# Splitting the 125-partition loads of the graph layers into a 112-partition and a 13-partition DMA

A Trainium2 kernel in raw Bass, reviewed for correctness before it was run.

## The reference

~~~python
import numpy as np
import jax
import jax.numpy as jnp
def _softmax(x, axis=-1):
    return jax.nn.softmax(x, axis=axis)
def _gelu(x):
    return jax.nn.gelu(x, approximate=True)
def _silu(x):
    return jax.nn.silu(x)
def _sigmoid(x):
    return jax.nn.sigmoid(x)
def _layernorm(x, axis=-1, eps=1e-05):
    m = jnp.mean(x, axis=axis, keepdims=True)
    v = jnp.var(x, axis=axis, keepdims=True)
    return (x - m) / jnp.sqrt(v + eps)
def _scatter_add(tgt, idx, src, axis=0):
    return tgt.at[idx].add(src)
def _segment_sum(src, seg, n):
    return jax.ops.segment_sum(src, seg, n)
kernel_name = 'mk_gnn_ffn_d1_gnn_r8_36dc0c'
def setup_inputs(seed: int=0):
    np.random.seed(seed)
    _w = jnp.asarray
    def _rec_inputs():
        import jax
        import jax.numpy as jnp
        _gk = jax.random.key(seed)
        x = -0.0002117 + 1 * jax.random.normal(jax.random.fold_in(_gk, 1), (1250, 1024), jnp.float32)
        src = jax.random.randint(jax.random.fold_in(_gk, 2), (40000,), 0, 1250, jnp.int32)
        dst = jnp.minimum((1250 * jax.random.uniform(jax.random.fold_in(_gk, 3), (40000,)) ** 2.0).astype(jnp.int32), 9999)
        _o = jnp.argsort(dst, stable=True)
        src = src[_o]
        dst = dst[_o]
        return (x, src, dst)
    x, src, dst = _rec_inputs()
    def _L0_gnn_setup():
        import jax, jax.numpy as jnp
        import numpy as np
        N_NODES = 3125
        N_EDGES = 50000
        D = 1024
        def _sage_layer(h, edge_src, edge_dst, deg_inv, W_self, W_neigh, b):
            msg = h[edge_src]
            agg = jax.ops.segment_sum(msg, edge_dst, num_segments=h.shape[0])
            mean = agg * deg_inv[:, None]
            return h @ W_self + mean @ W_neigh + b
        key = jax.random.key(seed)
        ks = jax.random.split(key, 8)
        s = 1.0 / np.sqrt(D)
        return {'x': jax.random.normal(ks[0], (N_NODES, D), dtype=jnp.float32), 'edge_src': jax.random.randint(ks[1], (N_EDGES,), 0, N_NODES, dtype=jnp.int32), 'edge_dst': jax.random.randint(ks[2], (N_EDGES,), 0, N_NODES, dtype=jnp.int32), 'W_self0': jax.random.normal(ks[3], (D, D), dtype=jnp.float32) * s, 'W_neigh0': jax.random.normal(ks[4], (D, D), dtype=jnp.float32) * s, 'b0': jnp.zeros((D,), dtype=jnp.float32), 'W_self1': jax.random.normal(ks[5], (D, D), dtype=jnp.float32) * s, 'W_neigh1': jax.random.normal(ks[6], (D, D), dtype=jnp.float32) * s, 'b1': jnp.zeros((D,), dtype=jnp.float32)}
    _L0_gnn_all = _L0_gnn_setup()
    _L0_gnn_in = {k: v for k, v in _L0_gnn_all.items() if k in ('W_self0', 'W_neigh0', 'b0', 'W_self1', 'W_neigh1', 'b1')}
    del _L0_gnn_all
    def _L0_ffn_setup():
        import jax, jax.numpy as jnp
        import numpy as np
        import math
        BETA = 0.9
        THRESHOLD = 1.0
        NUM_STEPS = 5
        ALPHA = 2.0
        @jax.custom_vjp
        def spike_fn(u):
            return (u > 0).astype(u.dtype)
        def _spike_fwd(u):
            return (spike_fn(u), u)
        def _spike_bwd(u, g):
            s = jnp.pi / 2.0 * ALPHA * u
            return (g * (ALPHA / 2.0) / (1.0 + s * s),)
        spike_fn.defvjp(_spike_fwd, _spike_bwd)
        key = jax.random.key(seed)
        k1, k2, k3 = jax.random.split(key, 3)
        n_embd = 1024
        x = jax.random.normal(k1, (4, 256, n_embd), dtype=jnp.float32)
        W_fc = jax.random.normal(k2, (4 * n_embd, n_embd), dtype=jnp.float32) / math.sqrt(n_embd)
        W_proj = jax.random.normal(k3, (n_embd, 4 * n_embd), dtype=jnp.float32) / math.sqrt(4 * n_embd)
        return {'x': x, 'W_fc': W_fc, 'W_proj': W_proj}
    _L0_ffn_all = _L0_ffn_setup()
    _L0_ffn_in = {k: v for k, v in _L0_ffn_all.items() if k in ('W_fc', 'W_proj')}
    del _L0_ffn_all
    return {'x': x, 'src': src, 'dst': dst, 'L0_gnn_W_self0': _L0_gnn_in['W_self0'], 'L0_gnn_W_neigh0': _L0_gnn_in['W_neigh0'], 'L0_gnn_b0': _L0_gnn_in['b0'], 'L0_gnn_W_self1': _L0_gnn_in['W_self1'], 'L0_gnn_W_neigh1': _L0_gnn_in['W_neigh1'], 'L0_gnn_b1': _L0_gnn_in['b1'], 'L0_ffn_W_fc': _L0_ffn_in['W_fc'], 'L0_ffn_W_proj': _L0_ffn_in['W_proj']}
def reference(x, src, dst, L0_gnn_W_self0, L0_gnn_W_neigh0, L0_gnn_b0, L0_gnn_W_self1, L0_gnn_W_neigh1, L0_gnn_b1, L0_ffn_W_fc, L0_ffn_W_proj):
    import jax
    import jax.numpy as jnp
    def _L0_gnn_ref(x, edge_src, edge_dst, W_self0, W_neigh0, b0, W_self1, W_neigh1, b1):
        import jax, jax.numpy as jnp
        import numpy as np
        N_NODES = 3125
        N_EDGES = 50000
        D = 1024
        def _sage_layer(h, edge_src, edge_dst, deg_inv, W_self, W_neigh, b):
            msg = h[edge_src]
            agg = jax.ops.segment_sum(msg, edge_dst, num_segments=h.shape[0])
            mean = agg * deg_inv[:, None]
            return h @ W_self + mean @ W_neigh + b
        N = x.shape[0]
        deg = jax.ops.segment_sum(jnp.ones_like(edge_dst, dtype=x.dtype), edge_dst, num_segments=N)
        deg_inv = 1.0 / jnp.maximum(deg, 1.0)
        h = jax.nn.relu(_sage_layer(x, edge_src, edge_dst, deg_inv, W_self0, W_neigh0, b0))
        out = _sage_layer(h, edge_src, edge_dst, deg_inv, W_self1, W_neigh1, b1)
        return out
    def _L0_ffn_ref(x, W_fc, W_proj):
        import jax, jax.numpy as jnp
        import numpy as np
        import math
        BETA = 0.9
        THRESHOLD = 1.0
        NUM_STEPS = 5
        ALPHA = 2.0
        @jax.custom_vjp
        def spike_fn(u):
            return (u > 0).astype(u.dtype)
        def _spike_fwd(u):
            return (spike_fn(u), u)
        def _spike_bwd(u, g):
            s = jnp.pi / 2.0 * ALPHA * u
            return (g * (ALPHA / 2.0) / (1.0 + s * s),)
        spike_fn.defvjp(_spike_fwd, _spike_bwd)
        h = jnp.square(jax.nn.relu(jnp.einsum('bsd,fd->bsf', x, W_fc)))
        y = jnp.einsum('bsf,df->bsd', h, W_proj)
        def step(mem, _):
            reset = jax.lax.stop_gradient(spike_fn(mem - THRESHOLD))
            mem_new = BETA * mem + y - reset * THRESHOLD
            spk = spike_fn(mem_new - THRESHOLD)
            return (mem_new, spk)
        mem0 = jnp.zeros_like(y)
        _, spks = jax.lax.scan(step, mem0, None, length=NUM_STEPS)
        return jnp.sum(spks, axis=0) / NUM_STEPS
    x = x + _L0_gnn_ref(_layernorm(x, axis=-1), src, dst, L0_gnn_W_self0, L0_gnn_W_neigh0, L0_gnn_b0, L0_gnn_W_self1, L0_gnn_W_neigh1, L0_gnn_b1)
    x = x + _L0_ffn_ref(_layernorm(x, axis=-1)[None], L0_ffn_W_fc, L0_ffn_W_proj)[0]
    return x
_drawn_inputs = setup_inputs
def setup_inputs(seed=0):
    import zlib
    import numpy as np
    out = dict(_drawn_inputs(seed))
    spreads = {'L0_gnn_b0': (0.0, 0.1), 'L0_gnn_b1': (0.0, 0.1)}
    factors = {}
    for name, (base, spread) in spreads.items():
        noise = np.random.default_rng([zlib.crc32(name.encode()), seed]).standard_normal(out[name].shape)
        drawn = base * np.exp(spread * noise) if base else spread * noise
        out[name] = jnp.asarray(drawn.astype(out[name].dtype))
    for name, factor in factors.items():
        out[name] = (out[name] * factor).astype(out[name].dtype)
    return out
~~~

## The kernel before

This version passed the check below.

Parts that the change does not touch are left out, as marked.

~~~python
from contextlib import ExitStack
import concourse.bass as bass
from concourse import mybir
F32 = mybir.dt.float32
F32R = mybir.dt.float32r
BF16 = mybir.dt.bfloat16
F16 = mybir.dt.float16
I32 = mybir.dt.int32
ALU = mybir.AluOpType
ACT = mybir.ActivationFunctionType
AX = mybir.AxisListType
ds = bass.ds
NODES, D, F, EDGES = 1250, 1024, 4096, 40000
P = 125
TILES = NODES // P
KD = D // 128
CHUNKS = EDGES // P
GROUP = 4
GROUPS = CHUNKS // GROUP
HALF = 512
COUNT_COLS = ((0, 418), (418, 416), (834, 416))
HI, LO = 0, 1
EPS = 1e-5
LN_STEPS = 9
EXACT_COUNT = 4095.0
STEPS, BETA, THRESHOLD = 5, 0.9, 1.0
F_TILE = 128
F_TILES = F // F_TILE
BLOCK = 4
BLOCKS = F_TILES // BLOCK
GROUPS_OF_TILES = ((0, 6, ((0, 376), (376, 374))), (6, 4, ((0, 500),)))
Y_START = 16
ADDED = (2 * GROUPS_OF_TILES[0][1] * BLOCKS, 2 * GROUPS_OF_TILES[1][1] * (BLOCKS - 1))
LIF_STEPS = 3 * (STEPS - 1) + 2
SPIKE_SLOTS = 13
MEM_STEPS = 2 * (STEPS - 1)
PASSES = ((HI, HI), (HI, LO), (LO, HI))
def gnn_ffn(nc, x, dst_cols, src_cols, dst_rows, w_self0, w_neigh0, b0, w_self1, w_neigh1, b1,
            w_fc, w_proj, out):
    with ExitStack() as ctx:
        def sem(name):
            return ctx.enter_context(nc.semaphore(name))
        counts_dram = nc.dram_tensor("counts_dram", (TILES, P, NODES), F32, kind="Internal").ap()
        at_dram = nc.dram_tensor("at_dram", (TILES, P, TILES, 2, P), F32, kind="Internal").ap()
        xt_dram = [nc.dram_tensor(f"xt{l}_dram", (TILES, 128, 2, KD, P), F32, kind="Internal").ap()
                   for l in range(2)]
        x2_dram = [nc.dram_tensor(f"x2{g}_dram", (128, KD, 2, count * P), F32, kind="Internal").ap()
                   for g, (_, count, _) in enumerate(GROUPS_OF_TILES)]
        x1_dram = nc.dram_tensor("x1_dram", (NODES, D), F32, kind="Internal").ap()
# ... lines 50 to 84 left out
        at_tile_at = cursor[0]
        at_tile = put("at_tile", [P, TILES, 2, P], F32R)
        rows = [put(f"rows{j}", [P, D], F32) for j in range(4)]
        xt_out_at = cursor[0]
        xt_out = put("xt_out", [128, 2, KD, P], F32R)
        bias = put("bias", [P, D], F32)
        counts_back = at(at_tile_at, "counts_back", [P, 2, NODES], F32)
        turned = at(xt_out_at, "turned", [P, TILES, 2, P], F32R)
        graph_end = cursor[0]
# ... lines 94 to 159 left out
        bank = ctx.enter_context(nc.psum_tensor("bank", [128, 8, HALF], F32))
# ... lines 161 to 173 left out
        counts_stored = sem("counts_stored")
        counts_in = [sem(f"counts_in{j}") for j in range(2)]
        counts_turned = sem("counts_turned")
        turned_high = sem("turned_high")
# ... lines 178 to 191 left out
        x2_stored = sem("x2_stored")
        x_in = [sem(f"x_in{j}") for j in range(2)]
        ln_steps = [sem(f"ln_steps{l}") for l in range(2)]
        ln_std = [sem(f"ln_std{l}") for l in range(2)]
# ... lines 196 to 201 left out
        z_low = sem("z_low")
        at_in = sem("at_in")
        at_used = sem("at_used")
        bias_in = sem("bias_in")
        self_taken = sem("self_taken")
        x1_ready = sem("x1_ready")
        x1_stored = sem("x1_stored")
        x1_free = sem("x1_free")
        res_in = sem("res_in")
        res_used = sem("res_used")
        x2_in = [sem(f"x2_in{k}") for k in range(KD)]
# ... lines 213 to 230 left out
        signs = sem("signs")
        spikes_ready = sem("spikes_ready")
        spikes_counted = sem("spikes_counted")
        result_ready = sem("result_ready")
        out_stored = [sem(f"out_stored{g}") for g in range(2)]
        ROUNDS = ((0, 4), (4, 4), (8, 2))
        PAIRS = TILES // 2
        def range_registers(engine, name):
            return [engine.alloc_register(f"{name}_{end}{j}") for j in range(2) for end in ("first", "end")]
        def load_ranges(engine, registers, i):
            engine.load(registers, group_range[0:1, ds(4 * i, 4)])
            values = [bass.RuntimeValue.of_register_unchecked(register, min_val=end, max_val=GROUPS - 1 + end)
                      for register, end in zip(registers, (0, 1, 0, 1))]
            return values[0:2], values[2:4]
        LAST_HALVES = 2 * n1 // P
        MEM_STAGES = [[(half - late, step + late * MEM_STEPS // 2) for step in range(MEM_STEPS // 2) for late in (0, 1)
                       if 0 <= half - late < LAST_HALVES] for half in range(LAST_HALVES + 1)]
        MEM_ORDER = [entry for stage in MEM_STAGES for entry in stage]
        SPIKE_STAGES = [[(half, 0)] * (half < LAST_HALVES) + [(h, (step + 1) // 2) for h, step in stage if step % 2 == 1]
                        for half, stage in enumerate(MEM_STAGES)]
        SPIKE_ORDER = [entry for stage in SPIKE_STAGES for entry in stage]
        def mem_of(half, t):
            return (lif_a, lif_b)[t % 2][:, half % 2 * HALF:(half % 2 + 1) * HALF]
        def half_of(tiles, half):
            return tiles[:, half // 2, half % 2 * HALF:(half % 2 + 1) * HALF]
        def raw_w(k):
            return w_raw[:, k, :] if k < 2 else w_landing[:, k, LO, :]
        block = ctx.enter_context(nc.Block())
        @block.sync
        def _(sp):
            w_dram = [v.rearrange("(k p) n -> k p n", p=128) for v in (w_neigh0, w_self0, w_neigh1, w_self1)]
            x_tiles = x.rearrange("(t p) d -> t p d", p=P)
            def load_w(phase, k):
                if phase > 0:
                    if k < 2:
                        sp.wait_ge(w_low, KD * (phase - 1) + k + 1)
                    elif k < KD - 1:
                        sp.wait_ge(w_used, (KD - 1) * (TILES * phase - 1) + k + 1)
                    else:
                        sp.wait_ge(dense_done, 2 * TILES * phase)
                sp.dma_start(raw_w(k), w_dram[phase][k]).then_inc(w_in[k], 16)
            def load_xt(phase, n, j):
                sp.wait_ge(dense_done, 2 * (TILES * phase + n - 1))
                sp.dma_start(xt[j][:, :, :, :].bitcast(F32),
                             xt_dram[phase // 2][ds(n, 1)].rearrange("a p h k m -> (a p) h k m")).then_inc(xt_in[j], 16)
            sp.dma_start(dst_int[:, :], dst_rows).then_inc(rows_in, 16)
            sp.dma_start(edge_int[:, 0, :], src_cols).then_inc(edges_in, 16)
            sp.dma_start(edge_int[:, 1, :], dst_cols).then_inc(edges_in, 16)
            sp.dma_start(rows[0][:, :], x_tiles[0]).then_inc(x_in[0], 16)
            sp.dma_start(rows[1][:, :], x_tiles[1]).then_inc(x_in[1], 16)
            for k in range(KD):
                load_w(0, k)
            load_w(1, 0)
            load_w(1, 1)
            def load_counts(n, j):
                sp.wait_ge(counts_stored, 16 * (n + 1))
                if not isinstance(n, int) or n > 1:
                    sp.wait_ge(counts_turned, 3 * n - 3)
                sp.dma_start(counts_back[:, j, :], counts_dram[ds(n, 1)].rearrange("a p m -> (a p) m")).then_inc(counts_in[j], 16)
            def load_x(n, j):
                sp.wait_ge(row_ready[0], n - 1)
                sp.dma_start(rows[j][:, :], x_tiles[ds(n, 1)].rearrange("a p d -> (a p) d")).then_inc(x_in[j], 16)
            load_counts(0, 0)
            load_counts(1, 1)
            with sp.Fori(1, PAIRS) as i:
                for j in range(2):
                    load_x(2 * i + j, j)
                    load_counts(2 * i + j, j)
            def load_rest(phase, stored, need):
                sp.wait_ge(stored, need)
                load_xt(phase, 0, 0)
                for k in range(2, KD):
                    load_w(phase, k)
            for l in range(2):
                own = 2 * l + 1
                if l == 1:
                    load_rest(2, xt_stored[1], 16)
                    sp.wait_ge(xt_stored[1], 32)
                    load_xt(2, 1, 1)
                    load_w(own, 0)
                    load_w(own, 1)
                    with sp.Fori(1, PAIRS) as i:
                        for j in range(2):
                            sp.wait_ge(xt_stored[1], 16 * (2 * i + j + 1))
                            load_xt(2, 2 * i + j, j)
                load_rest(own, xt_stored[l], 16 * (TILES - 1))
                def load_at(n):
                    sp.wait_ge(at_used, TILES * l + n + 1)
                    sp.dma_start(at_tile[:, :, :, :].bitcast(F32),
                                 at_dram[ds(n, 1)].rearrange("a p s h m -> (a p) s h m")).then_inc(at_in, 16)
                def load_res(n):
                    sp.wait_ge(res_used, n + 1)
                    sp.dma_start(rows[0][:, :], x_tiles[ds(n, 1)].rearrange("a p d -> (a p) d")).then_inc(res_in, 16)
                if l == 0:
                    sp.wait_ge(counts_turned, 3 * TILES)
                load_at(0)
                sp.wait_ge(xt_stored[l], 16 * TILES)
                load_xt(own, 1, 1)
                if l == 0:
                    sp.wait_ge(at_stored, 16 * TILES)
                else:
                    sp.wait_ge(self_taken, TILES + 1)
                sp.dma_start(bias[:, :], (b0, b1)[l].partition_broadcast(P)).then_inc(bias_in, 16)
                if l == 0:
                    load_w(2, 0)
                    load_w(2, 1)
                else:
                    load_res(0)
                    load_res(1)
                with sp.Fori(1, PAIRS) as i:
                    for j in range(2):
                        load_xt(own, 2 * i + j, j)
                        load_at(2 * i + j - 1)
                        if l == 1:
                            load_res(2 * i + j)
                load_at(TILES - 1)
            def load_fc(m, q, f, after_first=True):
                if after_first:
                    sp.wait_ge(fc_low, m - 1)
                sp.dma_start(fc_raw[:, q, :, :], w_fc[ds(f, 1)].rearrange("a p k c -> (a p) k c")).then_inc(fc_in[q], 16)
            def load_pr(m, q, f, after_first=True):
                if after_first:
                    sp.wait_ge(pr_low, m - 1)
                sp.dma_start(pr_raw[:, q, :], w_proj[ds(f, 1)].rearrange("a p d -> (a p) d")).then_inc(pr_in[q], 16)
            sp.wait_ge(w_low, 4 * KD)
            sp.wait_ge(x2_stored, 32 * GROUPS_OF_TILES[0][1])
            for k in range(KD):
                last_w = ((k + 1) * 2 * n0 - 1) // (2 * D)
# ... lines 359 to 378 left out
        def _(pool):
# ... lines 380 to 406 left out
            with pool.Fori(0, PAIRS) as i:
                for j in range(2):
                    pool.wait_ge(counts_copied, 2 * i + j + 3)
                    pool.dma_start(counts_dram[ds(2 * i + j, 1)].rearrange("a p m -> (a p) m"),
                                   counts[:, j, :]).then_inc(counts_stored, 16)
                    pool.wait_ge(counts_stored, 16 * (2 * i + j + 1))
                    pool.sem_inc(counts_free, 1)
            def store_row(l, n, tile):
                pool.wait_ge(row_high[l], 2 * n + 2)
                pool.wait_ge(row_low[l], 2 * n + 4)
                pool.dma_start(xt_dram[l][ds(n, 1)].rearrange("a p h k m -> (a p) h k m"),
                               tile[:, :, :, :].bitcast(F32)).then_inc(xt_stored[l], 16)
            def free_row(l, n):
                pool.wait_ge(xt_stored[l], 16 * (n + 1))
                pool.sem_inc(row_free[l], 1)
            def store_first_pass(n, j):
                pool.wait_ge(turned_high, 3 * n + 3)
                pool.wait_ge(turned_low, 3 * n + 5)
                pool.dma_start(at_dram[ds(n, 1)].rearrange("a p s h m -> (a p) s h m"),
                               turned[:, :, :, :].bitcast(F32)).then_inc(at_stored, 16)
                free_row(0, n)
# ... lines 428 to 443 left out
            for g, (first, count, _) in enumerate(GROUPS_OF_TILES):
                with pool.Fori(first, first + count) as n:
                    pool.wait_ge(x1_ready, n + 1)
                    pool.dma_start(x1_dram.rearrange("(t p) d -> t p d", p=P)[ds(n, 1)].rearrange("a p d -> (a p) d"),
                                   rows[1][:, :]).then_inc(x1_stored, 16)
                    pool.wait_ge(x1_stored, 16 * (n + 1))
                    pool.sem_inc(x1_free, 1)
                    pool.wait_ge(row_high[2], 2 * n + 2)
                    pool.wait_ge(row_low[2], 2 * n + 4)
                    for h in (HI, LO):
                        pool.dma_start(x2_dram[g][:, :, h, ds((n - first) * P, P)],
                                       xt_out[:, h, :, :].bitcast(F32)).then_inc(x2_stored, 16)
                    pool.wait_ge(x2_stored, 32 * (n + 1))
# ... lines 457 to 471 left out
        def _(act):
# ... lines 473 to 482 left out
            def dst_one_hots(t, first, end):
                with act.Fori(first, end) as g:
                    for h, (q, last) in enumerate(((0, 1), (2, 2))):
                        act.wait_ge(dst_hot_ready[h], visit)
                        for c in range(q, last + 1):
                            ins = nc.scalar.activation(dist[:, c, :], iota[:, ds(t * P, P)], ACT.Square,
                                                       bias=minus_dst_f[:, ds(g * GROUP + c, 1)])
                        ins.then_inc(dist_ready[h], 1)
                        act.wait_ge(dist_ready[h], visit)
                        act.wait_ge(hot_used[last], visit)
                        nc.scalar.activation(dst_hot[:, q:last + 1, :], dist[:, q:last + 1, :],
                                             ACT.Relu, bias=1.0, scale=-1.0).then_inc(dst_hot_ready[h], 1)
                    act.reg_add(visit, visit, 1)
            def copy_counts(t, j):
                act.wait_ge(counts_summed, t + 1)
                act.wait_ge(counts_free, t + 1)
                for b, (c0, n) in enumerate(COUNT_COLS):
                    ins = nc.scalar.activation(counts[:, j, c0:c0 + n], bank[0:P, 3 * j + b, 0:n], ACT.Copy,
                                               accum_out=deg[:, ds(t, 1), b])
                ins.then_inc(counts_copied, 1)
            def standard_deviation(l, n, j):
                act.wait_ge(ln_steps[l], LN_STEPS * n + 4)
                nc.scalar.activation(std[:, j:j + 1], mean_var[:, j, 1:2], ACT.Sqrt,
                                     bias=eps_col[:, :]).then_inc(ln_std[l], 1)
            even, odd = load_ranges(act, registers, 0)
            dst_one_hots(0, *even)
# ... lines 509 to 539 left out
            def high_of_z(l, n, j):
                for q in range(2):
                    act.wait_ge(dense_done, 2 * (2 * TILES * l + n) + q + 1)
                    nc.scalar.activation(z[:, ds(n, 1), HI, q * HALF:(q + 1) * HALF],
                                         bank[0:P, 2 * j + q, :].unsqueeze(1), ACT.Copy).then_inc(z_high, 1)
            def high_of_w(phase):
# ... lines 546 to 636 left out
            for spike, (half, s) in enumerate(SPIKE_ORDER):
# ... lines 638 to 643 left out
                if spike >= 2:
                    act.wait_ge(spikes_ready, spike - 1)
                nc.scalar.activation(sign[:, spike % 2, :], source, ACT.Sign, bias=1.0, scale=-1.0).then_inc(signs, 1)
                if spike > 0:
                    spikes_from_signs(spike - 1)
            spikes_from_signs(len(SPIKE_ORDER) - 1)
        @block.vector
        def _(dve):
# ... lines 652 to 688 left out
            def src_one_hots(t, first, end):
                with dve.Fori(first, end) as g:
                    for q in range(GROUP):
                        dve.wait_ge(hot_used[q], visit)
                        if q == GROUP - 1:
                            nc.vector.tensor_scalar(dst_hot[:, q, :], iota[:, ds(t * P, P)],
                                                    dst_f[:, ds(g * GROUP + q, 1)], None, ALU.is_equal)
                        nc.vector.tensor_scalar(src_hot[:, q, :], iota[:, :], src_f[:, ds(g * GROUP + q, 1)],
                                                None, ALU.is_equal).then_inc(src_hot_ready[q], 1)
                    dve.reg_add(visit, visit, 1)
            def layer_norm(l, n, j, source, target):
                for q in range(2):
                    nc.vector.bn_stats(stats[:, j, q, :], source[:, q * HALF:(q + 1) * HALF]).then_inc(ln_steps[l], 1)
                dve.wait_ge(ln_steps[l], LN_STEPS * n + 2)
                nc.vector.memset(newton[:, j:j + 1], 0.0).then_inc(ln_steps[l], 1)
                nc.vector.bn_aggr(mean_var[:, j, :], stats[:, j, :, :]).then_inc(ln_steps[l], 1)
                dve.wait_ge(ln_std[l], n + 1)
                nc.vector.reciprocal(rstd[:, j:j + 1], std[:, j:j + 1]).then_inc(ln_steps[l], 1)
                nc.vector.tensor_scalar(newton[:, j:j + 1], mean_var[:, j, 1:2], EPS, None, ALU.add).then_inc(ln_steps[l], 1)
                dve.wait_ge(ln_steps[l], LN_STEPS * n + 6)
                nc.vector.scalar_tensor_tensor(out=newton[:, j:j + 1], in0=rstd[:, j:j + 1], scalar=rstd[:, j:j + 1],
                                               in1=newton[:, j:j + 1], op0=ALU.mult, op1=ALU.mult).then_inc(ln_steps[l], 1)
                dve.wait_ge(ln_steps[l], LN_STEPS * n + 7)
                nc.vector.tensor_scalar(newton[:, j:j + 1], newton[:, j:j + 1], -0.5, 1.5, ALU.mult, ALU.add).then_inc(ln_steps[l], 1)
                dve.wait_ge(ln_steps[l], LN_STEPS * n + 8)
                nc.vector.tensor_tensor(rstd[:, j:j + 1], rstd[:, j:j + 1], newton[:, j:j + 1], ALU.mult).then_inc(ln_steps[l], 1)
                dve.wait_ge(ln_steps[l], LN_STEPS * n + 9)
                nc.vector.tensor_scalar(target[:, :], source[:, :], mean_var[:, j, 0:1], rstd[:, j:j + 1],
                                        ALU.subtract, ALU.mult).then_inc(row_ready[2 * l], 1)
            def norm_x(n, j):
                if isinstance(n, int):
                    dve.wait_ge(x_in[j], 16 * (n // 2 + 1))
                else:
                    dve.wait_ge(x_in[j], 8 * (n - j) + 16)
                layer_norm(0, n, j, rows[j], rows[2 + j])
            def low_of_row(l, n, tile, relu=False):
                for q in range(2):
                    dve.wait_ge(row_high[l], 2 * n + q + 1)
                    source = bank[:, 6 + q, 0:4 * P].rearrange("p (k m) -> p k m", k=4)
                    high = tile[:, HI, 4 * q:4 * q + 4, :].bitcast(F32)
                    low = tile[:, LO, 4 * q:4 * q + 4, :]
                    if relu:
                        ins = nc.vector.scalar_tensor_tensor(out=low, in0=source, scalar=0.0, in1=high,
                                                             op0=ALU.max, op1=ALU.subtract)
                    else:
                        ins = nc.vector.tensor_tensor(low, source, high, ALU.subtract)
                    ins.then_inc(row_low[l], 1)
            def low_of_turned(n, j, r):
                s0, c = ROUNDS[r]
                dve.wait_ge(turned_high, 3 * n + r + 1)
                nc.vector.tensor_tensor(turned[:, s0:s0 + c, LO, :],
                                        bank[0:P, 4 + (3 * j + r) % 2, 0:c * P].rearrange("p (s m) -> p s m", s=c),
                                        turned[:, s0:s0 + c, HI, :].bitcast(F32), ALU.subtract).then_inc(turned_low, 1)
            def low_of_z(l, n, j):
                for q in range(2):
                    dve.wait_ge(z_high, 2 * TILES * l + 2 * n + q + 1)
                    nc.vector.tensor_tensor(z[:, ds(n, 1), LO, q * HALF:(q + 1) * HALF],
                                            bank[0:P, 2 * j + q, :].unsqueeze(1),
                                            z[:, ds(n, 1), HI, q * HALF:(q + 1) * HALF].bitcast(F32),
                                            ALU.subtract).then_inc(z_low, 1)
            def low_of_w(phase):
# ... lines 750 to 785 left out
            dve.wait_ge(deg_steps, 3)
            nc.vector.reciprocal(dinv[:, :], dinv[:, :]).then_inc(deg_steps, 1)
            dve.wait_ge(deg_turned, 1)
            nc.vector.tensor_reduce(many[:, :], bank[0:1, 3, 0:P], AX.X, ALU.max).then_inc(deg_steps, 1)
            dve.wait_ge(deg_steps, 5)
            nc.vector.tensor_scalar(many_int[:, :], many[:, :], EXACT_COUNT, None, ALU.is_gt).then_inc(many_ready, 1)
            with dve.Fori(0, PAIRS - 1) as i:
                first_pass(2 * i, 0)
                first_pass(2 * i + 1, 1)
            first_pass(TILES - 2, 0)
            first_pass(TILES - 1, 1)
            def low_of_fc(m, q):
                dve.wait_ge(fc_high, m + 1)
                nc.vector.tensor_tensor(fc_w[:, q, :, LO, :], fc_raw[:, q, :, :],
                                        fc_w[:, q, :, HI, :].bitcast(F32), ALU.subtract).then_inc(fc_low, 1)
            def take_self(l, n):
                dve.wait_ge(dense_done, 2 * (TILES * (2 * l + 1) + n + 1))
                if l == 1:
                    dve.wait_ge(x1_free, n + 1)
                if not isinstance(n, int) or n > 0:
                    dve.wait_ge(row_ready[l + 1], n)
                nc.vector.tensor_tensor(rows[1][:, :].rearrange("p (q c) -> p q c", q=2), bank[0:P, 0:2, :],
                                        bias[:, :].rearrange("p (q c) -> p q c", q=2), ALU.add).then_inc(self_taken, 1)
                if l == 1:
                    dve.wait_ge(self_taken, TILES + n + 2)
                    dve.wait_ge(res_in, 16 * (n + 1))
                    nc.vector.tensor_tensor(rows[1][:, :], rows[1][:, :], rows[0][:, :], ALU.add).then_inc(res_used, 1)
            def take_aggregate(l, n, j):
                dve.wait_ge(at_used, TILES * l + n + 2)
                dve.wait_ge((self_taken, res_used)[l], n + 2)
                target = rows[2 + j] if l == 0 else rows[1]
                ins = nc.vector.scalar_tensor_tensor(out=target[:, :].rearrange("p (q c) -> p q c", q=2),
                                                     in0=bank[0:P, 2:4, :], scalar=dinv[:, ds(n, 1)],
                                                     in1=rows[1][:, :].rearrange("p (q c) -> p q c", q=2),
                                                     op0=ALU.mult, op1=ALU.add)
                if l == 0:
                    ins.then_inc(row_ready[1], 1)
                else:
                    ins.then_inc(x1_ready, 1)
                    dve.wait_ge(x1_ready, n + 1)
                    layer_norm(1, n, j, rows[1], rows[2 + j])
            def tile_of_pass(l, n, j):
                take_self(l, n)
                low_of_row(l + 1, n - 1, xt_out, relu=(l == 0))
                if isinstance(n, int):
                    if l == 0:
                        low_of_w(2)
                    else:
                        low_of_fc(0, 0)
                take_aggregate(l, n, j)
            for l in range(2):
                if l == 1:
                    low_of_z(1, 0, 0)
                    low_of_row(1, TILES - 1, xt_out, relu=True)
                    low_of_z(1, 1, 1)
                    with dve.Fori(1, PAIRS - 1) as i:
                        low_of_z(1, 2 * i, 0)
                        low_of_z(1, 2 * i + 1, 1)
                    low_of_z(1, TILES - 2, 0)
                    low_of_w(3)
                    low_of_z(1, TILES - 1, 1)
                dve.wait_ge(bias_in, 16 * (l + 1))
                take_self(l, 0)
                take_aggregate(l, 0, 0)
                with dve.Fori(0, PAIRS - 1) as i:
                    tile_of_pass(l, 2 * i + 1, 1)
                    tile_of_pass(l, 2 * i + 2, 0)
                tile_of_pass(l, TILES - 1, 1)
            def low_of_pr(m, j):
                dve.wait_ge(pr_high, m + 1)
                nc.vector.tensor_tensor(pr_of(j)[:, LO, :], pr_raw[:, j % 2, :],
                                        pr_of(j)[:, HI, :].bitcast(F32), ALU.subtract).then_inc(pr_low, 1)
            def square_and_low(bank_index, slot, hid, c0, n):
                dve.wait_ge(hid_relu, bank_index + 3)
                dve.wait_ge(hid_low, bank_index + 1)
                nc.vector.tensor_tensor(square[:, slot, 0:n], relu[:, slot, 0:n], relu[:, slot, 0:n],
                                        ALU.mult).then_inc(hid_square, 1)
                dve.wait_ge(hid_square, bank_index + 1)
                dve.wait_ge(hid_high, bank_index + 1)
                nc.vector.tensor_tensor(hid[:, LO, c0:c0 + n], square[:, slot, 0:n],
                                        hid[:, HI, c0:c0 + n].bitcast(F32), ALU.subtract).then_inc(hid_low, 1)
            def lif_step(step, n):
                mem, drive, count = lif_a[:, :].unsqueeze(1), lif_b[:, :].unsqueeze(1), lif_c[:, :].unsqueeze(1)
                inp, x1_part = y0[:, ds(n, 1), :], x1_0[:, ds(n, 1), :]
                kind, s = (step - 1) % 3, (step - 1) // 3
                source = inp if s == 0 else mem
                dve.wait_ge(lif_steps, LIF_STEPS * n + step + 1)
# ... lines 873 to 969 left out
        def _(pe):
# ... lines 971 to 998 left out
                        ins.then_inc(hot_used[q], 1)
                    pe.reg_add(visit, visit, 1)
                    pe.reg_add(next_visit, next_visit, 1)
                for b, (c0, n) in enumerate(COUNT_COLS):
                    ins = nc.tensor.matmul(bank[0:P, 3 * j + b, 0:2], zero_w[:, :], iota[:, 0:2],
                                           start=False, stop=True)
                ins.then_inc(counts_summed, 1)
            with pe.Fori(0, PAIRS) as i:
                even, odd = load_ranges(pe, registers, i)
                sum_counts(2 * i, 0, *even)
                sum_counts(2 * i + 1, 1, *odd)
            pe.sem_inc(at_used, 1)
            def turn_row(l, n, j):
                pe.wait_ge(row_ready[l], n + 1)
                for q in range(2):
                    pe.wait_ge(row_low[l], 2 * n + q + 1)
                    for k in range(4):
                        c = (4 * q + k) * 128
                        ins = nc.tensor.transpose(bank[:, 6 + q, k * P:(k + 1) * P], rows[2 + j][:, c:c + 128],
                                                  ident[0:P, 0:P])
                    ins.then_inc(row_turned[l], 1)
            def turn_counts(n, j, r):
                s0, c = ROUNDS[r]
                if r == 0:
                    if isinstance(n, int):
                        pe.wait_ge(counts_in[j], 16 * (n // 2 + 1))
                    else:
                        pe.wait_ge(counts_in[j], 8 * (n - j) + 16)
                pe.wait_ge(turned_low, 3 * n + r + 1)
                for s in range(c):
                    ins = nc.tensor.transpose(bank[0:P, 4 + (3 * j + r) % 2, s * P:(s + 1) * P],
                                              counts_back[:, j, (s0 + s) * P:(s0 + s + 1) * P], ident[0:P, 0:P])
                ins.then_inc(counts_turned, 1)
            def dense(phase, n, j, first_bank, between=None):
                if phase > 0:
                    if isinstance(n, int):
                        pe.wait_ge(xt_in[j], 16 * (PAIRS * (phase - 1) + n // 2 + 1))
                    else:
                        pe.wait_ge(xt_in[j], 16 * (PAIRS * (phase - 1) + 1) + 8 * (n - j))
                for k in range(KD):
                    if k == KD // 2 and between is not None:
                        between()
                    if isinstance(n, int) and n == 0:
                        pe.wait_ge(w_low, KD * phase + k + 1)
                    for m, (a, b) in enumerate(PASSES):
                        for q in range(2):
                            ins = nc.tensor.matmul(bank[0:P, first_bank + q, :], xt[j][:, a, k, :],
                                                   w[:, k, b, q * HALF:(q + 1) * HALF],
                                                   start=(k == 0 and m == 0), stop=(k == KD - 1 and m == 2))
                            if k == KD - 1 and m == 2:
                                ins.then_inc(dense_done, 1)
                    if k < KD - 1:
                        ins.then_inc(w_used, 1)
            def z_of_tile(l, n, j, between=None):
                pe.wait_ge(z_low, 2 * TILES * l + 2 * n + 2)
                dense(2 * l, n, j, 2 * j, between)
            def first_pass(n, j):
                if not isinstance(n, int) or n + 1 < TILES:
                    turn_row(0, n + 1, 1 - j)
                turn_counts(n, j, 0)
                turn_counts(n, j, 1)
                pe.wait_ge(row_low[0], 2 * n + 4)
                z_of_tile(0, n, j, between=lambda: turn_counts(n, j, 2))
            turn_row(0, 0, 0)
            pe.wait_ge(deg_steps, 2)
            nc.tensor.transpose(bank[0:1, 3, 0:P], deg_max[:, :], ident[0:P, 0:P]).then_inc(deg_turned, 1)
            first_pass(0, 0)
            pe.wait_ge(many_ready, 1)
            big_counts = pe.value_load(many_int[0:1, 0:1], min_val=0, max_val=1)
            first_pass(1, 1)
            with pe.Fori(1, PAIRS - 1) as i:
                first_pass(2 * i, 0)
                first_pass(2 * i + 1, 1)
            first_pass(TILES - 2, 0)
            first_pass(TILES - 1, 1)
            def self_of_tile(l, n, j):
                pe.wait_ge(self_taken, TILES * l + n + 1)
                dense(2 * l + 1, n, j, 0)
            def aggregate(l, n):
                pe.wait_ge(at_in, 16 * (TILES * l + n + 1))
                if isinstance(n, int) and n == 0:
                    pe.wait_ge(z_low, 2 * TILES * (l + 1) + 4)
                else:
                    pe.wait_ge((row_ready[1], x1_ready)[l], n)
                def products(part, s):
                    for b in (HI, LO):
                        for q in range(2):
                            first = part == HI and s == 0 and b == HI
                            last = part == HI and s == TILES - 1 and b == LO
                            ins = nc.tensor.matmul(bank[0:P, 2 + q, :], at_tile[:, s, part, :],
                                                   z[:, s, b, q * HALF:(q + 1) * HALF], start=first, stop=last)
                    return ins
                for s in range(TILES - 1):
                    products(HI, s)
                with pe.If(big_counts):
                    for s in range(TILES):
                        products(LO, s)
                products(HI, TILES - 1).then_inc(at_used, 1)
            for l in range(2):
                if l == 1:
                    pe.wait_ge(self_taken, TILES + 1)
                    z_of_tile(1, 0, 0)
                    turn_row(1, TILES - 1, 1)
                    pe.wait_ge(row_ready[1], TILES)
                    z_of_tile(1, 1, 1)
# ... lines 1104 to 1191 left out
def kernel(x, src, dst, L0_gnn_W_self0, L0_gnn_W_neigh0, L0_gnn_b0, L0_gnn_W_self1, L0_gnn_W_neigh1, L0_gnn_b1,
# ... lines 1193 to 1198 left out
    arrays = {
# ... lines 1200 to 1202 left out
        "dst_rows": np.asarray(dst).reshape(GROUPS, GROUP * P),
        "w_self0": L0_gnn_W_self0, "w_neigh0": L0_gnn_W_neigh0, "b0": L0_gnn_b0,
        "w_self1": L0_gnn_W_self1, "w_neigh1": L0_gnn_W_neigh1, "b1": L0_gnn_b1,
        "w_fc": np.asarray(L0_ffn_W_fc).reshape(F_TILES, F_TILE, KD, 128).transpose(0, 3, 2, 1),
        "w_proj": np.asarray(L0_ffn_W_proj).T.reshape(F_TILES, F_TILE, D),
# ... lines 1208 to 1210 left out
    args = {name: nc.dram_tensor(name, a.shape, mybir.dt.from_np(a.dtype), kind="ExternalInput").ap()
            for name, a in arrays.items()}
    args["out"] = nc.dram_tensor("out", (NODES, D), F32, kind="ExternalOutput").ap()
# ... lines 1214 to 1217 left out
~~~

## The change

The graph layers work on tiles of 125 partitions, and 125 has no divisor above 5 within the engine limit of 16, so each such load runs on few DMA engines. The change issues every SBUF load of `x`, the counts, the aggregation tile, the residual rows and the bias as two DMAs over `ROW_PARTS`, 112 rows and then 13, so that 16 and 13 engines take part. Both DMAs of a tile raise the same semaphore, and each consumer's threshold is doubled to wait for both.

~~~diff
--- before.py
+++ after.py
@@ -252,8 +252,9 @@
         def mem_of(half, t):
             return (lif_a, lif_b)[t % 2][:, half % 2 * HALF:(half % 2 + 1) * HALF]
         def half_of(tiles, half):
             return tiles[:, half // 2, half % 2 * HALF:(half % 2 + 1) * HALF]
+        ROW_PARTS = ((0, 112), (112, P))
         def raw_w(k):
             return w_raw[:, k, :] if k < 2 else w_landing[:, k, LO, :]
         block = ctx.enter_context(nc.Block())
         @block.sync
@@ -275,22 +276,27 @@
                              xt_dram[phase // 2][ds(n, 1)].rearrange("a p h k m -> (a p) h k m")).then_inc(xt_in[j], 16)
             sp.dma_start(dst_int[:, :], dst_rows).then_inc(rows_in, 16)
             sp.dma_start(edge_int[:, 0, :], src_cols).then_inc(edges_in, 16)
             sp.dma_start(edge_int[:, 1, :], dst_cols).then_inc(edges_in, 16)
-            sp.dma_start(rows[0][:, :], x_tiles[0]).then_inc(x_in[0], 16)
-            sp.dma_start(rows[1][:, :], x_tiles[1]).then_inc(x_in[1], 16)
+            for j in range(2):
+                for a, b in ROW_PARTS:
+                    sp.dma_start(rows[j][a:b, :], x_tiles[j, a:b]).then_inc(x_in[j], 16)
             for k in range(KD):
                 load_w(0, k)
             load_w(1, 0)
             load_w(1, 1)
             def load_counts(n, j):
                 sp.wait_ge(counts_stored, 16 * (n + 1))
                 if not isinstance(n, int) or n > 1:
                     sp.wait_ge(counts_turned, 3 * n - 3)
-                sp.dma_start(counts_back[:, j, :], counts_dram[ds(n, 1)].rearrange("a p m -> (a p) m")).then_inc(counts_in[j], 16)
+                for a, b in ROW_PARTS:
+                    sp.dma_start(counts_back[a:b, j, :],
+                                 counts_dram[ds(n, 1), a:b].rearrange("a p m -> (a p) m")).then_inc(counts_in[j], 16)
             def load_x(n, j):
                 sp.wait_ge(row_ready[0], n - 1)
-                sp.dma_start(rows[j][:, :], x_tiles[ds(n, 1)].rearrange("a p d -> (a p) d")).then_inc(x_in[j], 16)
+                for a, b in ROW_PARTS:
+                    sp.dma_start(rows[j][a:b, :],
+                                 x_tiles[ds(n, 1), a:b].rearrange("a p d -> (a p) d")).then_inc(x_in[j], 16)
             load_counts(0, 0)
             load_counts(1, 1)
             with sp.Fori(1, PAIRS) as i:
                 for j in range(2):
@@ -315,13 +321,16 @@
                             load_xt(2, 2 * i + j, j)
                 load_rest(own, xt_stored[l], 16 * (TILES - 1))
                 def load_at(n):
                     sp.wait_ge(at_used, TILES * l + n + 1)
-                    sp.dma_start(at_tile[:, :, :, :].bitcast(F32),
-                                 at_dram[ds(n, 1)].rearrange("a p s h m -> (a p) s h m")).then_inc(at_in, 16)
+                    for a, b in ROW_PARTS:
+                        sp.dma_start(at_tile[a:b, :, :, :].bitcast(F32),
+                                     at_dram[ds(n, 1), a:b].rearrange("a p s h m -> (a p) s h m")).then_inc(at_in, 16)
                 def load_res(n):
                     sp.wait_ge(res_used, n + 1)
-                    sp.dma_start(rows[0][:, :], x_tiles[ds(n, 1)].rearrange("a p d -> (a p) d")).then_inc(res_in, 16)
+                    for a, b in ROW_PARTS:
+                        sp.dma_start(rows[0][a:b, :],
+                                     x_tiles[ds(n, 1), a:b].rearrange("a p d -> (a p) d")).then_inc(res_in, 16)
                 if l == 0:
                     sp.wait_ge(counts_turned, 3 * TILES)
                 load_at(0)
                 sp.wait_ge(xt_stored[l], 16 * TILES)
@@ -329,9 +338,10 @@
                 if l == 0:
                     sp.wait_ge(at_stored, 16 * TILES)
                 else:
                     sp.wait_ge(self_taken, TILES + 1)
-                sp.dma_start(bias[:, :], (b0, b1)[l].partition_broadcast(P)).then_inc(bias_in, 16)
+                for a, b in ROW_PARTS:
+                    sp.dma_start(bias[a:b, :], (b0, b1)[l].partition_broadcast(b - a)).then_inc(bias_in, 16)
                 if l == 0:
                     load_w(2, 0)
                     load_w(2, 1)
                 else:
@@ -716,11 +726,11 @@
                 nc.vector.tensor_scalar(target[:, :], source[:, :], mean_var[:, j, 0:1], rstd[:, j:j + 1],
                                         ALU.subtract, ALU.mult).then_inc(row_ready[2 * l], 1)
             def norm_x(n, j):
                 if isinstance(n, int):
-                    dve.wait_ge(x_in[j], 16 * (n // 2 + 1))
+                    dve.wait_ge(x_in[j], 32 * (n // 2 + 1))
                 else:
-                    dve.wait_ge(x_in[j], 8 * (n - j) + 16)
+                    dve.wait_ge(x_in[j], 16 * (n - j) + 32)
                 layer_norm(0, n, j, rows[j], rows[2 + j])
             def low_of_row(l, n, tile, relu=False):
                 for q in range(2):
                     dve.wait_ge(row_high[l], 2 * n + q + 1)
@@ -807,9 +817,9 @@
                 nc.vector.tensor_tensor(rows[1][:, :].rearrange("p (q c) -> p q c", q=2), bank[0:P, 0:2, :],
                                         bias[:, :].rearrange("p (q c) -> p q c", q=2), ALU.add).then_inc(self_taken, 1)
                 if l == 1:
                     dve.wait_ge(self_taken, TILES + n + 2)
-                    dve.wait_ge(res_in, 16 * (n + 1))
+                    dve.wait_ge(res_in, 32 * (n + 1))
                     nc.vector.tensor_tensor(rows[1][:, :], rows[1][:, :], rows[0][:, :], ALU.add).then_inc(res_used, 1)
             def take_aggregate(l, n, j):
                 dve.wait_ge(at_used, TILES * l + n + 2)
                 dve.wait_ge((self_taken, res_used)[l], n + 2)
@@ -843,9 +853,9 @@
                         low_of_z(1, 2 * i + 1, 1)
                     low_of_z(1, TILES - 2, 0)
                     low_of_w(3)
                     low_of_z(1, TILES - 1, 1)
-                dve.wait_ge(bias_in, 16 * (l + 1))
+                dve.wait_ge(bias_in, 32 * (l + 1))
                 take_self(l, 0)
                 take_aggregate(l, 0, 0)
                 with dve.Fori(0, PAIRS - 1) as i:
                     tile_of_pass(l, 2 * i + 1, 1)
@@ -1020,11 +1030,11 @@
             def turn_counts(n, j, r):
                 s0, c = ROUNDS[r]
                 if r == 0:
                     if isinstance(n, int):
-                        pe.wait_ge(counts_in[j], 16 * (n // 2 + 1))
+                        pe.wait_ge(counts_in[j], 32 * (n // 2 + 1))
                     else:
-                        pe.wait_ge(counts_in[j], 8 * (n - j) + 16)
+                        pe.wait_ge(counts_in[j], 16 * (n - j) + 32)
                 pe.wait_ge(turned_low, 3 * n + r + 1)
                 for s in range(c):
                     ins = nc.tensor.transpose(bank[0:P, 4 + (3 * j + r) % 2, s * P:(s + 1) * P],
                                               counts_back[:, j, (s0 + s) * P:(s0 + s + 1) * P], ident[0:P, 0:P])
@@ -1074,9 +1084,9 @@
             def self_of_tile(l, n, j):
                 pe.wait_ge(self_taken, TILES * l + n + 1)
                 dense(2 * l + 1, n, j, 0)
             def aggregate(l, n):
-                pe.wait_ge(at_in, 16 * (TILES * l + n + 1))
+                pe.wait_ge(at_in, 32 * (TILES * l + n + 1))
                 if isinstance(n, int) and n == 0:
                     pe.wait_ge(z_low, 2 * TILES * (l + 1) + 4)
                 else:
                     pe.wait_ge((row_ready[1], x1_ready)[l], n)
~~~

## The check

The check is the build for the chip, then a run in the instruction-level simulator with its race detector on. The run must end, and the outputs must be finite and agree with the reference within bounds. The ways it can end:

A. it passes
B. a data race: two accesses to the same memory (SBUF, PSUM or DRAM) that nothing orders, a PSUM bank conflict among them
C. a semaphore race: a wait that different increments can meet, or an increment or clear that is not ordered with a wait and can change what the wait sees
D. deadlock or hang: instructions wait on each other for ever, whether the build finds the cycle, the simulator stops, or the run times out
E. NaN or inf turns up in an output or on the way
F. wrong values: finite, but they differ from the reference by more than the check allows
G. a read of memory that was never written or still holds another tile's data, or an access out of bounds
H. the build refuses the kernel: no space, an operand or instruction that the hardware rules do not allow, or a check of the builder such as low-precision accumulation
I. the chip stops the program with an error

## The review, before the run

**Why the split.** By the Trainium skill's page "DMA: Bandwidth & Descriptors", a DMA runs on the largest k up to 16 that divides the slowest dims. That gives 5 for 125 rows, 16 for 112 and 13 for 13. `ROW_PARTS = ((0, 112), (112, P))` with P = 125 covers every partition once, so no row stays unwritten.

**Two DMAs in flight on one semaphore.** This is the main hazard, because a partial threshold could be met by a mix of the two. Every changed wait asks for the full total of all DMAs issued so far, so it needs both parts. `x2_stored` already works this way: two DMAs per tile, and a wait for `32 * (n + 1)`.

On the semaphores listed here the next pair overwrites the same buffer, so it must also not start before the previous wait has passed:
- `x_in[j]`: `load_x(n)` waits `row_ready[0] >= n - 1`. That is raised by the last instruction of tile n-2's norm, which follows its `x_in` wait. Safe.
- `counts_in[j]`: `load_counts(n)` waits `counts_turned >= 3n - 3`, which is all three rounds of tile n-2. Safe.
- `at_in`: `load_at(n)` waits `at_used >= TILES * l + n + 1`. With the initial `pe.sem_inc(at_used, 1)`, that means aggregate n-1 is done. Safe.
- `res_in`: `load_res(n)` waits `res_used >= n + 1`. `load_res(1)` therefore waits until `take_self(1, 0)` has read `rows[0]`. Safe.
- `bias_in`: the second load waits `self_taken >= TILES + 1`, so every layer-0 read of `bias` is over. Safe.

**Counts per trip.**
- `norm_x`: an integer n of 0 or 1 waits for 32, and n = 8 waits for 160 after five pairs. In a loop, `16 * (n - j) + 32` with n = 2i + j gives 32(i + 1). The look-ahead tile 2i + 2 with j = 0 gives 32(i + 2). Both are exact.
- `turn_counts` uses the same formula. Loop trips 1 to 3 give 64, 96 and 128, and the unrolled last pair waits for 160.
- `aggregate`: `32 * (TILES * l + n + 1)` ends at 640, and 20 tiles of two DMAs supply 640.
- `take_self`: `32 * (n + 1)` ends at 320, matching ten pairs.
- Bias waits are 32 and then 64, matching two pairs.

No shown wait on these five semaphores keeps its old multiple.

**Buffer reuse.** `counts_back` shares its address with `at_tile`. `sp.wait_ge(counts_turned, 3 * TILES)` still precedes both parts of `load_at(0)`. The guard waits sit before each `for a, b` loop on the same queue, so they cover both DMAs. The two parts write disjoint partitions, so they do not conflict with each other.

**DRAM ordering.** The `counts_stored`, `at_stored` and `xt_stored` waits are unchanged. The stores remain single DMAs, and the split reads cover the same bytes.

**Shapes.** `x_tiles[j, a:b]` is [b-a, 1024], and `partition_broadcast(b - a)` matches `bias[a:b, :]`. The bitcast after a partition slice leaves the free dims alone. DMAs may start at partition 112. The names `a` and `b` do not shadow `b0` or `b1`.

**Least trusted place.** It is `x_tiles[ds(n, 1), a:b].rearrange("a p d -> (a p) d")`, with its counterparts on `counts_dram` and `at_dram`. Before, `a` had step 125·1024, equal to p's count times its step, so the merge was exact. Now p counts 112 or 13 while `a` keeps its step, so the dims merge only because `a` has size 1. A builder that compares steps without excusing unit dims would refuse this. A unit dim contributes no step, so the merged pattern is well defined and should be accepted.

**Numerics.** The same bytes reach the same places and no arithmetic changes.

Chances: A 78%, B 4%, C 3%, D 2%, E 1%, F 1%, G 1%, H 9%, I 1%.

Forecast: A

## The result

The version passed the check. It also gave the right result on a Trainium2 chip.

## Which parts matter

Each of these was run through the same check:

- the change without its part at lines 279 to 292 (from `sp.dma_start(rows[0][:, :], x_tiles[0]).then_inc(x_in[0], 16)`) of the kernel before: deadlocked ("DeadlockException: Deadlock detected! / simulate(): machine quiescent with 19 timeline(s) still parked — deadlock: /   core 0 I-1177: parked on SemWait { wait: SyncWait { sync_type: semaphore, id: 152, ant_name: Some("ln_steps0"), wait_mode: sem_ge_imm, wait_value: Some(4), wait_reg: None }, receive_overhead_ns: 8 }")
- the change without its part at lines 319 to 333 (from `sp.dma_start(at_tile[:, :, :, :].bitcast(F32),`) of the kernel before: deadlocked ("DeadlockException: Deadlock detected! / simulate(): machine quiescent with 6 timeline(s) still parked — deadlock: /   core 0 I-1394: parked on SemWait { wait: SyncWait { sync_type: semaphore, id: 160, ant_name: Some("row_turned1"), wait_mode: sem_ge_reg, wait_value: None, wait_reg: Some("Activation_tmp_1391") }, receive_overhead_ns: 8 }")
- the change without its part at lines 1024 to 1078 (from `pe.wait_ge(counts_in[j], 16 * (n // 2 + 1))`) of the kernel before: failed with a semaphore race ("SemaphoreRace: PE (I-4069) waits for semaphore $122 counts_in0 >= 16, which can be met by SP (I-150) (incremented it to 16) and also by SP (I-151) (incremented it to 32): on hardware the wait may pass after either.")

## Why

Two things had to be checked: that every threshold asks for both parts of every pair issued so far, and that no further pair starts on that semaphore until that wait has passed.

**Both halves must agree.** Three runs show this, each leaving out one group of edits.

- PE waits left at the old multiple (lines 1024 to 1078): the check reports `counts_in0 >= 16`, which SP I-150 meets by raising it to 16 and I-151 by raising it to 32. The first two increments of `counts_in[0]` are the two parts of `load_counts(0, 0)`. The new `32 * (n // 2 + 1)` is met only after both.
- Loads of `x` and the counts left whole (279 to 292), waits doubled: deadlock.
  - On ACT, `act.wait_ge(ln_steps[l], LN_STEPS * n + 4)` comes before the `Sqrt`. The parked value is 4, an immediate on `ln_steps0`, so n = 0.
  - On DVE, `norm_x` waits on `x_in[j]` before `layer_norm` starts `bn_stats`, and tile 0 wants 32.
  - On SP, one whole load has given 16. The next on `x_in[0]` is `load_x(2, 0)`, whose `sp.wait_ge(row_ready[0], n - 1)` stands before its DMA and needs 1. That 1 comes only from the end of tile 0's norm.
  - So ACT waits for DVE, and DVE waits for a load that waits for DVE. The printout does not show where SP itself stood.
- `at_tile`, residual and bias loads left whole (319 to 333): deadlock, with ACT parked on `row_turned1`.
  - On DVE, `bias_in` at 32 comes before `take_self(0, 0)`. One whole load gives 16, and SP's second bias load stands after a wait for `self_taken` at `TILES + 1`.
  - On PE, `aggregate(0, 0)` wants `at_in` at 32. `load_at(1)` stands behind `at_used` at 2, which that same aggregate raises.
  - By the code either cycle is enough (they were not run apart). No output row of layer 0 becomes ready, so PE's `turn_row(1, ...)` never raises `row_turned[1]`.

**Pairs stay apart.** Where a pair follows an earlier one on its semaphore, the existing guard stands before its `for a, b in ROW_PARTS`, so it covers both DMAs:

- `load_x(n)` follows tile n-2's norm.
- `load_counts(n)` follows all rounds of tile n-2, through `3 * n - 3`.
- `load_at(n)` follows the preceding aggregate.
- `load_res(n)` waits `res_used >= n + 1`.

Guards placed between the two parts, or dropped, could let at least one part of the next pair overwrite data still being read (not run).

**Loop forms.** For n = 2i + j, `16 * (n - j) + 32` is 32(i + 1). Changing the constant but keeping the factor 8 would ask for 48 at i = 1, which is a partial pair (not run).

**Aliased memory.** `counts_back` lies on `at_tile`. `sp.wait_ge(counts_turned, 3 * TILES)` still precedes both parts of `load_at(0)`.

**Shapes.** The parts are 112 and 13 rows, disjoint and together 125. The build accepted `x_tiles[ds(n, 1), a:b].rearrange("a p d -> (a p) d")`, although the merged unit dimension no longer has a matching step.

**Not settled.** The DVE waits were never left out alone, and `at_in` was not separated from `counts_in`. The starting increments of `self_taken` and `res_used` are in lines left out. No timing is shown, so any gain in speed is open.

## On a chip

The Trainium skill's page "DMA: Bandwidth & Descriptors" says that engines finish independently and that only the full count shows all data landed, so the moment of each increment on a chip can differ from the simulator's. Waits for the full total, with no further pair issued before they pass, do not depend on that timing, and a right result on a Trainium2 chip is reported. Nothing shown says how many engines took part there or whether the loads became faster.

## The review in hindsight

The forecast of A was right. Two steps decided it: the finding that "Every changed wait asks for the full total of all DMAs issued so far, so it needs both parts", and the separate check that the next pair on each semaphore cannot start earlier. The runs confirm the first from both sides. Old PE waits with split loads gave a semaphore race, and new waits with whole loads deadlocked; old DVE waits were not run.

The sums for loop and unrolled trips were worked with real numbers and hold.

The place named as least trusted, the rearrange over a unit dimension, turned out to be accepted. Giving H 9% for it was reasonable, since no shown line used that exact form.

The statement that `load_res(1)` waits for `take_self(1, 0)` needs `res_used` to start at one. That increment is in lines left out, though `take_aggregate`'s `n + 2` on the same semaphore fits it.

## What to carry to other kernels

When one DMA becomes two on the same semaphore, change every wait on it, in the integer form and in the loop form, to the full total. In the runs here, PE waits left at the old value gave a semaphore race, and loads left whole under doubled waits gave a deadlock. Then, where the next pair overwrites the same buffer, check that a guard before it keeps it from starting until the present wait has passed and the buffer's last read is done, because a mixed count does not tell which bytes have landed and the new pair overwrites the buffer.
